# Query projection operands moved from F32R to fp16 high/low pairs, with the value-weight split given its own SBUF tensor

A Trainium2 kernel in raw Bass, reviewed for correctness before it was run.

## The reference

~~~python
import numpy as np
import jax
import jax.numpy as jnp
def _softmax(x, axis=-1):
    return jax.nn.softmax(x, axis=axis)
def _gelu(x):
    return jax.nn.gelu(x, approximate=True)
def _silu(x):
    return jax.nn.silu(x)
def _sigmoid(x):
    return jax.nn.sigmoid(x)
def _layernorm(x, axis=-1, eps=1e-05):
    m = jnp.mean(x, axis=axis, keepdims=True)
    v = jnp.var(x, axis=axis, keepdims=True)
    return (x - m) / jnp.sqrt(v + eps)
def _scatter_add(tgt, idx, src, axis=0):
    return tgt.at[idx].add(src)
def _segment_sum(src, seg, n):
    return jax.ops.segment_sum(src, seg, n)
kernel_name = 'mk_pixart_seq_d1_seqx_r2_67aa4b'
def setup_inputs(seed: int=0):
    np.random.seed(seed)
    _w = jnp.asarray
    def _rec_inputs():
        import jax
        import jax.numpy as jnp
        _rk = jax.random.key(seed)
        x = -0.0003929 + 0.9999 * jax.random.normal(jax.random.fold_in(_rk, 1), (16, 1024, 512), jnp.float32)
        _lenS = 1024 - jax.random.randint(jax.random.fold_in(_rk, 7), (16,), 0, max(1, 1024 // 4) + 1, jnp.int32)
        _lenS2 = 64 - jax.random.randint(jax.random.fold_in(_rk, 8), (16,), 0, max(1, 64 // 4) + 1, jnp.int32)
        _ctx_1024P = jax.random.normal(jax.random.fold_in(_rk, 11), (16, 16, 512), jnp.float32)
        _ctx_1024c = jax.random.dirichlet(jax.random.fold_in(_rk, 511), 0.3 * jnp.ones((16,), jnp.float32), (16, 64))
        _ctx_1024t = jnp.einsum('bsk,bkd->bsd', _ctx_1024c, _ctx_1024P)
        _ctx_1024t = _ctx_1024t * jax.lax.rsqrt(jnp.mean(jnp.square(_ctx_1024t)) + 1e-12) * 0.953939
        ctx_1024 = -1.39393e-06 + 0.999914 * (_ctx_1024t + 0.3 * jax.random.normal(jax.random.fold_in(_rk, 611), (16, 64, 512), jnp.float32))
        cond_1024 = -0.00920427 + 1.00102 * jax.random.normal(jax.random.fold_in(_rk, 12), (16, 512), jnp.float32)
        return (x, ctx_1024, cond_1024)
    x, ctx_1024, cond_1024 = _rec_inputs()
    def _L0_xcond_setup():
        import jax, jax.numpy as jnp
        import numpy as np
        EPS = 1e-05
        def _ada_ln(x, c, W_ss, b_ss):
            mu = jnp.mean(x, axis=-1, keepdims=True)
            var = jnp.mean((x - mu) ** 2, axis=-1, keepdims=True)
            h = (x - mu) / jnp.sqrt(var + EPS)
            ss = jax.nn.silu(c) @ W_ss + b_ss
            scale, bias = jnp.split(ss, 2, axis=-1)
            return (1.0 + scale)[:, None, :] * h + bias[:, None, :]
        key = jax.random.key(seed)
        ks = jax.random.split(key, 12)
        B, Lq, Lkv, H = (8, 1024, 256, 512)
        s = 0.02
        return {'x_q': jax.random.normal(ks[0], (B, Lq, H), jnp.float32), 'x_kv': jax.random.normal(ks[1], (B, Lkv, H), jnp.float32), 't_vec': jax.random.normal(ks[2], (B, H), jnp.float32), 'Wq': jax.random.normal(ks[3], (H, H), jnp.float32) * s, 'bq': jnp.zeros((H,), jnp.float32), 'Wkv': jax.random.normal(ks[4], (H, 2 * H), jnp.float32) * s, 'bkv': jnp.zeros((2 * H,), jnp.float32), 'Wp': jax.random.normal(ks[5], (H, H), jnp.float32) * s, 'bp': jnp.zeros((H,), jnp.float32), 'Wss_q': jax.random.normal(ks[6], (H, 2 * H), jnp.float32) * s, 'bss_q': jnp.zeros((2 * H,), jnp.float32), 'Wss_kv': jax.random.normal(ks[7], (H, 2 * H), jnp.float32) * s, 'bss_kv': jnp.zeros((2 * H,), jnp.float32)}
    _L0_xcond_all = _L0_xcond_setup()
    _L0_xcond_in = {k: v for k, v in _L0_xcond_all.items() if k in ('Wq', 'bq', 'Wkv', 'bkv', 'Wp', 'bp', 'Wss_q', 'bss_q', 'Wss_kv', 'bss_kv')}
    del _L0_xcond_all
    return {'x': x, 'ctx_1024': ctx_1024, 'cond_1024': cond_1024, 'L0_xcond_Wq': _L0_xcond_in['Wq'], 'L0_xcond_bq': _L0_xcond_in['bq'], 'L0_xcond_Wkv': _L0_xcond_in['Wkv'], 'L0_xcond_bkv': _L0_xcond_in['bkv'], 'L0_xcond_Wp': _L0_xcond_in['Wp'], 'L0_xcond_bp': _L0_xcond_in['bp'], 'L0_xcond_Wss_q': _L0_xcond_in['Wss_q'], 'L0_xcond_bss_q': _L0_xcond_in['bss_q'], 'L0_xcond_Wss_kv': _L0_xcond_in['Wss_kv'], 'L0_xcond_bss_kv': _L0_xcond_in['bss_kv']}
def reference(x, ctx_1024, cond_1024, L0_xcond_Wq, L0_xcond_bq, L0_xcond_Wkv, L0_xcond_bkv, L0_xcond_Wp, L0_xcond_bp, L0_xcond_Wss_q, L0_xcond_bss_q, L0_xcond_Wss_kv, L0_xcond_bss_kv):
    import jax
    import jax.numpy as jnp
    def _L0_xcond_ref(x_q, x_kv, t_vec, Wq, bq, Wkv, bkv, Wp, bp, Wss_q, bss_q, Wss_kv, bss_kv):
        import jax, jax.numpy as jnp
        import numpy as np
        EPS = 1e-05
        def _ada_ln(x, c, W_ss, b_ss):
            mu = jnp.mean(x, axis=-1, keepdims=True)
            var = jnp.mean((x - mu) ** 2, axis=-1, keepdims=True)
            h = (x - mu) / jnp.sqrt(var + EPS)
            ss = jax.nn.silu(c) @ W_ss + b_ss
            scale, bias = jnp.split(ss, 2, axis=-1)
            return (1.0 + scale)[:, None, :] * h + bias[:, None, :]
        B, Lq, H = x_q.shape
        Lkv = x_kv.shape[1]
        nh = 16
        dh = H // nh
        xq = _ada_ln(x_q, t_vec, Wss_q, bss_q)
        xkv = _ada_ln(x_kv, t_vec, Wss_kv, bss_kv)
        q = (xq @ Wq + bq).reshape(B, Lq, nh, dh)
        kv = (xkv @ Wkv + bkv).reshape(B, Lkv, 2, nh, dh)
        k = kv[:, :, 0]
        v = kv[:, :, 1]
        scores = jnp.einsum('bqhd,bkhd->bhqk', q, k) / jnp.sqrt(jnp.float32(dh))
        attn = jax.nn.softmax(scores, axis=-1)
        out = jnp.einsum('bhqk,bkhd->bqhd', attn, v).reshape(B, Lq, H)
        return x_q + (out @ Wp + bp)
    x = _L0_xcond_ref(x, ctx_1024, cond_1024, L0_xcond_Wq, L0_xcond_bq, L0_xcond_Wkv, L0_xcond_bkv, L0_xcond_Wp, L0_xcond_bp, L0_xcond_Wss_q, L0_xcond_bss_q, L0_xcond_Wss_kv, L0_xcond_bss_kv)
    return x
_drawn_inputs = setup_inputs
def setup_inputs(seed=0):
    import zlib
    import numpy as np
    out = dict(_drawn_inputs(seed))
    spreads = {'L0_xcond_bq': (0.0, 2.0),
     'L0_xcond_bkv': (0.0, 0.1),
     'L0_xcond_bp': (0.0, 0.1),
     'L0_xcond_bss_q': (0.0, 0.8),
     'L0_xcond_bss_kv': (0.0, 0.341)}
    factors = {'L0_xcond_Wq': 6.191, 'L0_xcond_Wss_q': 8.0}
    for name, (base, spread) in spreads.items():
        noise = np.random.default_rng([zlib.crc32(name.encode()), seed]).standard_normal(out[name].shape)
        drawn = base * np.exp(spread * noise) if base else spread * noise
        out[name] = jnp.asarray(drawn.astype(out[name].dtype))
    for name, factor in factors.items():
        out[name] = (out[name] * factor).astype(out[name].dtype)
    return out
~~~

## The kernel before

This version passed the check below.

Parts that the change does not touch are left out, as marked.

~~~python
from contextlib import ExitStack
import concourse.bass as bass
from concourse import mybir
ALU = mybir.AluOpType
ACT = mybir.ActivationFunctionType
F32 = mybir.dt.float32
F32R = mybir.dt.float32r
F16 = mybir.dt.float16
U32 = mybir.dt.uint32
AX_X = mybir.AxisListType.X
ABSMAX = bass.bass_isa.ReduceOp.absmax
P = 128
EPS = 1e-5
EXPONENT_BITS = 0x7F800000
TOP = 2.0 ** 14
def adaln_cross_attention(nc, x, ctx_in, cond, Wq, bq, Wkv, bkv, Wp, bp, Wss_q, bss_q, Wss_kv, bss_kv, out):
    B, LQ, H = x.shape
    LKV = ctx_in.shape[1]
    DH = 32
    NH = H // DH
    KC = H // P
    PER = LQ // P
    TILE = 4
    UNITS = B * PER
    PAIRS = NH // 2
    HPG = P // DH
    VC = DH + 1
    CT = B * LKV // P
    HALF = NH // 2
    BH = 8
    assert P == 2 * LKV and H == 512 and PER == 2 * TILE and NH == KC * HPG
    with ExitStack() as ctx:
        def sb(name, shape, dt, stack=ctx):
            return stack.enter_context(nc.sbuf_tensor(name, shape, dt))
        def psum(name, shape):
            return ctx.enter_context(nc.psum_tensor(name, shape, F32))
        def sem(name):
            return ctx.enter_context(nc.semaphore(name))
        ps_s = psum("ps_s", [P, 2, 512])
        ps_t = psum("ps_t", [P, 2, 512])
        ps_q = psum("ps_q", [P, 512])
        ps_o = psum("ps_o", [P, 512])
        ps_v = psum("ps_v", [P, 2, 512])
        first_banks = (ps_q, ps_o)
        ident = sb("ident", [P, P], F32)
        wq = sb("wq", [P, KC, H], F32)
        wp_hi = sb("wp_hi", [P, KC, H], F32R)
        wp_lo = sb("wp_lo", [P, KC, H], F32R)
        w_tmp = sb("w_tmp", [P, KC, P], F32)
        w_hi = sb("w_hi", [P, KC, H], F32R)
        w_lo = sb("w_lo", [P, KC, H], F32R)
        with ExitStack() as scratch:
            cx = sb("cx", [P, CT, H], F32, scratch)[:, :, :]
        k16 = sb("k16", [P, B, 2, KC, LKV], F16)
        kb = sb("kb", [P, 2, PAIRS, 2, LKV], F16)
        v_all = sb("v_all", [P, 2, B, PAIRS, DH], F16)
        vb = sb("vb", [P, 2, PAIRS, 2, VC], F16)
        v_scale = sb("v_scale", [P, CT, NH], F32)
        v_inv = sb("v_inv", [P, CT, NH], F32)
        bp_row = sb("bp_row", [P, H], F32)
        ssq = sb("ssq", [P, 2, KC, B], F32)
        bqT = sb("bqT", [P, B, KC], F32)
        one_sc = sb("one_sc", [P, B, KC], F32)
        lim = sb("lim", [P, 8], F32)
        lim_all = sb("lim_all", [P, 8], F32)
        lim_f = sb("lim_f", [P, 2], F32)
        lim_sum = sb("lim_sum", [P, 2], F32)
        qk_scale = sb("qk_scale", [P, 2], F32)
        exp_scale = sb("exp_scale", [P, 1], F32)
        one_half = sb("one_half", [P, 2], F32)
        y = sb("y", [P, 2, H], F32)
        cur_bq = sb("cur_bq", [P, KC], F32)
        cur_sc = sb("cur_sc", [P, KC], F32)
        cur_vs = sb("cur_vs", [P, NH], F32)
        v_scale_b = sb("v_scale_b", [P, B, NH], F32)
        half_neg = sb("half_neg", [P, CT], F32)
        x_in = sb("x_in", [P, 4, H], F32)
        xr = sb("xr", [P, 4, H], F32)
        st = sb("st", [P, 6], F32)
        mv = sb("mv", [P, 2, 2], F32)
        nmv = sb("nmv", [P, 2, 2], F32)
        sign = sb("sign", [P, 2], F32)
        eps = sb("eps", [P, 1], F32)
        veps = sb("veps", [P, 2], F32)
        rstd = sb("rstd", [P, 2], F32)
        xh = sb("xh", [P, 2, H], F32)
        first_rows = sb("first_rows", [P, 2, H], F32)
        pt_hi = sb("pt_hi", [P, PAIRS, P], F16)
        pt_lo = sb("pt_lo", [P, PAIRS, P], F16)
        mx = sb("mx", [P, NH], F32)
        rden = sb("rden", [P, NH], F32)
        rscale = sb("rscale", [P, NH], F32)
        o = sb("o", [P, NH, DH], F32)
        oT_hi = sb("oT_hi", [P, KC, P], F32R)
        oT_lo = sb("oT_lo", [P, KC, P], F32R)
        BSSQ, BSSKV, BQ, BK, BV = 0, 2 * KC, 4 * KC, 5 * KC, 6 * KC
        row_slots = first_rows[:, :, :]
        o_slot = o[:].rearrange("p h d -> p (h d)")
        brow = o_slot[0:7 * KC, 0:P]
        c_row = row_slots[0:B, 0, :]
        v16 = [t[:].rearrange("p g n -> p (g n)").rearrange("p (s n) -> p s n", s=2) for t in (pt_hi, pt_lo)]
        bv_cols = o_slot.rearrange("p (k n) -> p k n", k=KC)
        bias_t = sb("bias_t", [P, 7 * KC], F32)
        c_t = sb("c_t", [P, KC, B], F32)
        silu_t = sb("silu_t", [P, KC, B], F32)
        sig_t = sb("sig_t", [P, KC, B], F32)
        sh_q = sb("sh_q", [P, KC, B], F32)
        sc_kv = sb("sc_kv", [P, KC, B], F32)
        sh_kv = sb("sh_kv", [P, KC, B], F32)
        cst = sb("cst", [P, CT, 6], F32)
        cmv = sb("cmv", [P, CT, 2], F32)
        cveps = sb("cveps", [P, CT], F32)
        crstd = sb("crstd", [P, CT], F32)
        with ExitStack() as scratch:
            raw = sb("raw", [P, 8, KC * H], F32, scratch)
        xT_hi = sb("xT_hi", [P, 2, KC, 512], F32R)
        xT_lo = sb("xT_lo", [P, 2, KC, 512], F32R)
        qs = sb("qs", [P, 2, PAIRS, 512], F16)
        ctx_hi = sb("ctx_hi", [P, 2, KC, 512], F32R)
        with ExitStack() as scratch:
            ctx_lo = sb("ctx_lo", [P, 2, KC, 512], F32R, scratch)
        pr = sb("pr", [P, 2, NH, LKV], F32)
        wk_raw = raw[:, 0, :].rearrange("p (k n) -> p k n", k=KC)
        wv_raw = raw[:, 2, :].rearrange("p (k n) -> p k n", k=KC)
        wss = [raw[:, 4 + 2 * a:6 + 2 * a, :].rearrange("p a n -> p (a n)").rearrange("p (k n) -> p k n", k=KC)
               for a in range(2)]
        mod_rows = [raw[0:B, at, 0:2 * H] for at in (1, 5)]
        TURNED = 3
        turned = [raw[:, 4, H * a:H * (a + 1)] for a in range(TURNED)]
        k32 = [raw[:, 5, 2 * H + H * a:3 * H + H * a] for a in range(2)]
        wv_hi, wv_lo = xT_hi[:, 1], xT_lo[:, 1]
        wk_hi, wk_lo = wp_hi[:, :, :], wp_lo[:, :, :]
        cT_hi = [ctx_hi[:, 0], ctx_hi[:, 1]]
        cT_lo = [ctx_lo[:, 0], ctx_lo[:, 1]]
        squares = wp_lo[:, :, :]
        wp_raw = xr[:, :, :]
        ld_small, ld_ctx, ld_wv, ld_wk, ld_wq, ld_wp, ld_bp = (
            sem(n) for n in ("ld_small", "ld_ctx", "ld_wv", "ld_wk", "ld_wq", "ld_wp", "ld_bp"))
        ld_ss = [sem(f"ld_ss{k}") for k in range(KC)]
        ld_ssq = [sem(f"ld_ssq{k}") for k in range(KC)]
        id_zero, id_ready, zeros_ready, consts_ready, bd_ready = (
            sem(n) for n in ("id_zero", "id_ready", "zeros_ready", "consts_ready", "bd_ready"))
        small_turned, c_copied, c_exp, silu_step, mod_mm, mod_copied, mod_turned, mod_ready = (
            sem(n) for n in ("small_turned", "c_copied", "c_exp", "silu_step", "mod_mm", "mod_copied", "mod_turned",
                             "mod_ready"))
        bq_mm, bq_ready = sem("bq_mm"), sem("bq_ready")
        c_stats, c_mv, c_pool, cx_ready, cx_turned, c_mul, c_mod, cT_hi_done, cT_done = (
            sem(n) for n in ("c_stats", "c_mv", "c_pool", "cx_ready", "cx_turned", "c_mul", "c_mod", "cT_hi_done",
                             "cT_done"))
        wv_hi_done, wv_done, wk_hi_done, wk_done = (
            sem(n) for n in ("wv_hi_done", "wv_done", "wk_hi_done", "wk_done"))
        k_mm, k_ready, v_mm, v_copied, v_max, v_red, v_step, v_scaled, v_hi_done, v_lo_done, v_hi_placed, v_placed = (
            sem(n) for n in ("k_mm", "k_ready", "v_mm", "v_copied", "v_max", "v_red", "v_step", "v_scaled",
                             "v_hi_done", "v_lo_done", "v_hi_placed", "v_placed"))
        squared, lim_done, lim_red, lim_step, k32_done, k_hi_done = (
            sem(n) for n in ("squared", "lim_done", "lim_red", "lim_step", "k32_done", "k_hi_done"))
        wp_hi_done, wp_ready, bv_spread, bv_mm, bias_ready = (
            sem(n) for n in ("wp_hi_done", "wp_ready", "bv_spread", "bv_mm", "bias_ready"))
        x_loaded = [sem(f"x_loaded{i}") for i in range(4)]
        xr_loaded = [sem(f"xr_loaded{i}") for i in range(4)]
        stored = [sem(f"stored{i}") for i in range(4)]
        ln_bn, ln_mv, ln_step, xh_ready, xT_turned, xT_hi_done, xT_done = (
            sem(n) for n in ("ln_bn", "ln_mv", "ln_step", "xh_ready", "xT_turned", "xT_hi_done", "xT_done"))
        sc_staged, w_tmp_done, w_hi_done, w_done = (
            sem(n) for n in ("sc_staged", "w_tmp_done", "w_hi_done", "w_done"))
        bq_staged, q_mm, q_hi_done, q_done = (
            sem(n) for n in ("bq_staged", "q_mm", "q_hi_done", "q_done"))
        kb_dve_done, kb_act_done, vb_done, vs_staged = (
            sem(n) for n in ("kb_dve_done", "kb_act_done", "vb_done", "vs_staged"))
        s_mm, mx_done, sub_done, exp_done, p_turned, pt_hi_done, pt_done = (
            sem(n) for n in ("s_mm", "mx_done", "sub_done", "exp_done", "p_turned", "pt_hi_done", "pt_done"))
        pv_mm, rden_done, rscale_done, o_done, o_turned, oT_hi_done, oT_done = (
            sem(n) for n in ("pv_mm", "rden_done", "rscale_done", "o_done", "o_turned", "oT_hi_done", "oT_done"))
        vs_spread = sem("vs_spread")
        out_mm, xr_ready, y_copied, y_ready = sem("out_mm"), sem("xr_ready"), sem("y_copied"), sem("y_ready")
        SCALED_SC, EXP_SCALED = 7, 10
        x_units = x.rearrange("b (i p) d -> (b i) p d", p=P)
        out_units = out.rearrange("b (i p) d -> (b i) p d", p=P)
        def wait(eng, s, n):
            if not isinstance(n, int) or n > 0:
                eng.wait_ge(s, n)
        def unit(b, off):
            return PER * b + off
# ... lines 184 to 255 left out
        def _(pool):
# ... lines 257 to 279 left out
            def context_lo(n):
                half, m = n // KC, n % KC
                pool.wait_ge(cT_hi_done, n + 1)
                pool.tensor_tensor(cT_lo[half][:, m, :], turned[n % TURNED], cT_hi[half][:, m, :].bitcast(F32),
                                   ALU.subtract).then_inc(cT_done, 1)
            def value_scale(t):
                pool.wait_ge(v_max, t + 1)
# ... lines 287 to 291 left out
                    .then_inc(v_scaled, 1)
            def moments(b, off):
                if not exists(b, off):
                    return
                s = off % 2
                wait(pool, xh_ready, unit(b, off - 1))
                wait(pool, ln_mv, upto(b, off))
                pool.tensor_tensor(nmv[:, s, :], mv[:, s, :], sign[:, :], ALU.mult).then_inc(ln_step, 1)
                wait(pool, ln_step, 3 * unit(b, off) + 1)
                pool.tensor_tensor(veps[:, s:s + 1], nmv[:, s, 1:2], eps[:, :], ALU.add).then_inc(ln_step, 1)
                wait(pool, ln_step, 3 * unit(b, off) + 2)
                pool.tensor_tensor(rstd[:, s:s + 1], veps[:, s:s + 1], half_neg[:, 0:1], ALU.pow)\
                    .then_inc(ln_step, 1)
            def await_moments(b, off):
                if exists(b, off):
                    wait(pool, xT_turned, unit(b, off - 1))
                    wait(pool, ln_step, 3 * upto(b, off))
            def normalise(b, off):
                if exists(b, off):
                    s = off % 2
                    pool.tensor_scalar(xh[:, s, :], x_in[:, off % 4, :], nmv[:, s, 0:1], rstd[:, s:s + 1],
                                       ALU.add, ALU.mult).then_inc(xh_ready, 1)
            def residual(b, off):
                if exists(b, off):
                    s = off % 4
                    wait(pool, bias_ready, 1)
                    wait(pool, xr_loaded[s], 16 * (2 * b + off // 4 + 1))
                    pool.tensor_tensor(xr[:, s, :], xr[:, s, :], bp_row[:, :], ALU.add).then_inc(xr_ready, 1)
            def scaled_wq(b, m):
                if not batch_exists(b):
                    return
                if m == 0:
                    wait(pool, lim_step, SCALED_SC)
                    wait(pool, w_tmp_done, KC * b)
                    pool.tensor_copy(cur_sc[:, :], one_sc[:, b, :]).then_inc(sc_staged, 1)
                    wait(pool, sc_staged, b + 1)
                wait(pool, w_done, KC * b + m)
                if m == 0 and isinstance(b, int) and b == 0:
                    pool.wait_ge(ld_wq, 16)
                pool.tensor_tensor(w_tmp[:, :, :], wq[:, :, m * P:(m + 1) * P],
                                   cur_sc[:, :].unsqueeze(2).to_broadcast([P, KC, P]), ALU.mult)\
                    .then_inc(w_tmp_done, 1)
            def add_rows(b, off):
                if exists(b, off):
                    s = off % 4
                    wait(pool, y_copied, upto(b, off))
                    wait(pool, xr_ready, upto(b, off))
                    pool.tensor_tensor(xr[:, s, :], y[:, off % 2, :], xr[:, s, :], ALU.add).then_inc(y_ready, 1)
            def scaled_wq_lo(b, m):
                if batch_exists(b):
                    wait(pool, w_hi_done, KC * b + m + 1)
                    cols = slice(P * m, P * (m + 1))
                    pool.tensor_tensor(w_lo[:, :, cols], w_tmp[:, :, :], w_hi[:, :, cols].bitcast(F32), ALU.subtract)\
                        .then_inc(w_done, 1)
            def key_lo(n):
                h, m = n // KC, n % KC
                pool.wait_ge(k_hi_done, n + 1)
                pool.tensor_tensor(k16[:, BH * h:BH * (h + 1), 1, m, :], k32[n % 2].rearrange("p (b l) -> p b l", b=BH),
                                   k16[:, BH * h:BH * (h + 1), 0, m, :], ALU.subtract).then_inc(k_ready, 1)
            def limits():
                pool.wait_ge(squared, 2)
                pool.wait_ge(lim_done, 6)
                pool.partition_all_reduce(lim_all[:, :], lim[:, :], P, bass.bass_isa.ReduceOp.max).then_inc(lim_red, 1)
                pool.wait_ge(lim_red, 1)
                pool.tensor_tensor(lim_f[:, :], lim_all[:, 0:2], one_half[:, :], ALU.pow).then_inc(lim_red, 1)
            def step(b, i):
                moments(b, i + 8)
                await_moments(b, i + 8)
                residual(b, i - 3)
                normalise(b, i + 8)
                add_rows(b, i - 4)
                if 2 <= i <= 5:
                    scaled_wq_lo(b + 1, i - 2)
                if 1 <= i <= 4:
                    scaled_wq(b + 1, i - 1)
                if isinstance(b, int) and b == 0 and i in (1, 2):
                    wp_low(i - 1)
            def wp_low(part):
                pool.wait_ge(wp_hi_done, part + 1)
                ks = slice(KC // 2 * part, KC // 2 * (part + 1))
                pool.tensor_tensor(wp_lo[:, ks, :], wp_raw[:, ks, :], wp_hi[:, ks, :].bitcast(F32), ALU.subtract)\
                    .then_inc(wp_ready, 1)
            def prime():
                def layernorm(f):
                    moments(0, f)
                    await_moments(0, f)
                    normalise(0, f)
                for n in range(2 * KC):
                    context_lo(n)
                    if n == KC:
                        limits()
                    if KC < n < KC + 3:
                        scaled_wq(0, n - KC - 1)
                for t in range(CT):
                    value_scale(t)
                    if t > 0:
                        key_lo(t - 1)
                    if t < 6:
                        layernorm(t)
                    if 5 <= t < 7:
                        scaled_wq(0, t - 3)
                layernorm(6)
                layernorm(7)
                key_lo(CT - 1)
            every_step(pool, step, prime)
        @block.scalar
        def _(act):
# ... lines 399 to 405 left out
            act.wait_ge(mod_turned, 1)
            act.copy(wv_hi, wv_raw).then_inc(wv_hi_done, 1)
            def turned_x(b, off):
                if not exists(b, off):
                    return
                s = (off // 4) % 2
                cols = slice(P * (off % 4), P * (off % 4 + 1))
                wait(act, xT_turned, upto(b, off))
                if off % 4 == 0:
                    wait(act, q_mm, unit(b, off - 4))
                act.copy(xT_hi[:, s, :, cols], ps_t[:, 0, :].rearrange("p (k n) -> p k n", k=KC))\
                   .then_inc(xT_hi_done, 1)
            def turned_o(b, off):
# ... lines 419 to 470 left out
            def scaled_wq_hi(b, m):
# ... lines 472 to 474 left out
                wait(act, q_mm, PER * (b - 1) + 4 + m + 1)
                act.copy(w_hi[:, :, m * P:(m + 1) * P], w_tmp[:, :, :]).then_inc(w_hi_done, 1)
            def step(b, i):
                if not (isinstance(b, int) and b == 0 and i == 0):
# ... lines 479 to 571 left out
        def _(dve):
# ... lines 573 to 601 left out
            for t in range(CT):
                if t % (CT // 2) == 0:
                    dve.wait_ge(c_pool, 4 * t // CT + 2)
                dve.tensor_scalar(cx[:, t, :], cx[:, t, :], cmv[:, t, 0:1], crstd[:, t:t + 1],
                                  ALU.subtract, ALU.mult).then_inc(cx_ready, 1)
            def limits():
                dve.wait_ge(mod_ready, 4)
# ... lines 609 to 630 left out
                dve.tensor_scalar(one_sc[:, :, :], one_sc[:, :, :], qk_scale[:, 0:1], None, ALU.mult)\
                   .then_inc(lim_step, 1)
                dve.tensor_tensor(exp_scale[:, :], qk_scale[:, 0:1], qk_scale[:, 1:2], ALU.mult).then_inc(lim_step, 1)
                dve.wait_ge(lim_step, 8)
                dve.reciprocal(exp_scale[:, :], exp_scale[:, :]).then_inc(lim_step, 1)
                dve.wait_ge(lim_step, 9)
                dve.tensor_scalar(exp_scale[:, :], exp_scale[:, :], DH ** -0.5, None, ALU.mult).then_inc(lim_step, 1)
            def keys(n):
                m = n % KC
                dve.wait_ge(k_mm, n + 1)
                wait(dve, k_ready, n - 1)
                dve.tensor_scalar(k32[n % 2], ps_v[:, n % 2, :], bias_t[:, BK + m:BK + m + 1], qk_scale[:, 1:2],
                                  ALU.add, ALU.mult).then_inc(k32_done, 1)
            def value_max(t):
                dve.wait_ge(v_copied, t + 1)
                dve.tensor_reduce(v_inv[:, t, :], row_slots[:, t % 2, :].rearrange("p (h d) -> p h d", d=DH),
                                  AX_X, ALU.max, apply_absolute_value=True).then_inc(v_max, 1)
            def value_power(t):
                dve.wait_ge(v_red, t + 1)
                dve.tensor_scalar(v_scale[:, t, :], v_scale[:, t, :], 1e-30, 1.0 / TOP, ALU.max, ALU.mult)\
                   .then_inc(v_step, 1)
                dve.wait_ge(v_step, 3 * t + 1)
                dve.tensor_scalar(v_scale[:, t, :].bitcast(U32), v_scale[:, t, :].bitcast(U32), EXPONENT_BITS, None,
                                  ALU.bitwise_and).then_inc(v_step, 1)
                dve.wait_ge(v_step, 3 * t + 2)
                dve.reciprocal(v_inv[:, t, :], v_scale[:, t, :]).then_inc(v_step, 1)
            def value_place(t):
                s = t % 2
                dve.wait_ge(v_hi_done, t + 1)
                dve.tensor_tensor(v16[1][:, s, :], row_slots[:, s, :], v16[0][:, s, :], ALU.subtract)\
                   .then_inc(v_lo_done, 1)
                dve.wait_ge(v_lo_done, t + 1)
                place(dve.tensor_copy, 1, t).then_inc(v_placed, 1)
            def stats(b, off):
                if exists(b, off):
                    wait(dve, ln_mv, unit(b, off))
                    wait(dve, x_loaded[off % 4], 16 * (2 * b + off // 4 + 1))
                    dve.bn_stats(st[:, :], x_in[:, off % 4, :]).then_inc(ln_bn, 1)
            def await_stats(b, off):
                if exists(b, off):
                    wait(dve, xh_ready, unit(b, off - 1))
                    wait(dve, ln_bn, upto(b, off))
            def mean_var(b, off):
                if exists(b, off):
                    dve.bn_aggr(mv[:, off % 2, :], st[:, :]).then_inc(ln_mv, 1)
            def turned_x(b, off):
                if not exists(b, off):
                    return
                s = (off // 4) % 2
                cols = slice(P * (off % 4), P * (off % 4 + 1))
                wait(dve, xT_hi_done, upto(b, off))
                dve.tensor_tensor(xT_lo[:, s, :, cols], ps_t[:, 0, :].rearrange("p (k n) -> p k n", k=KC),
                                  xT_hi[:, s, :, cols].bitcast(F32), ALU.subtract).then_inc(xT_done, 1)
            def turned_o(b, off):
                if not exists(b, off):
                    return
                wait(dve, oT_hi_done, upto(b, off))
                dve.tensor_tensor(oT_lo[:, :, :], ps_t[:, bank_o(b, off), :].rearrange("p (k n) -> p k n", k=KC),
                                  oT_hi[:].bitcast(F32), ALU.subtract).then_inc(oT_done, 1)
            def denominators(b, off):
                if exists(b, off):
                    for h in range(2):
                        wait(dve, pv_mm, 2 * unit(b, off) + h + 1)
                        dve.reciprocal(rden[:, HALF * h:HALF * (h + 1)], ps_v[:, h, DH:HALF * VC:VC])\
                           .then_inc(rden_done, 1)
            def weights_o(b, off):
                if exists(b, off):
                    wait(dve, o_done, 2 * unit(b, off))
                    wait(dve, rden_done, 2 * upto(b, off))
                    dve.tensor_tensor(rscale[:, :], rden[:, :], cur_vs[:, :], ALU.mult).then_inc(rscale_done, 1)
            def normalise_o(b, off):
                if not exists(b, off):
                    return
                wait(dve, rscale_done, upto(b, off))
                wait(dve, o_turned, unit(b, off))
                for h in range(2):
                    hs = slice(HALF * h, HALF * (h + 1))
                    dve.tensor_tensor(o[:, hs, :],
                                      ps_v[:, h, 0:HALF * VC].rearrange("p (h c) -> p h c", c=VC)[:, :, 0:DH],
                                      rscale[:, hs].unsqueeze(2).to_broadcast([P, HALF, DH]), ALU.mult)\
                       .then_inc(o_done, 1)
            def key_blocks(b):
                if not batch_exists(b):
                    return
                wait(dve, s_mm, 2 * PER * b)
                for r in range(1, HPG):
                    rows = slice(DH * r, DH * (r + 1))
                    dve.tensor_copy(kb[rows, :, r // 2::2, r % 2, :], k16[rows, b, :, :, :]).then_inc(kb_dve_done, 1)
            def score_max(b, off, h):
                if exists(b, off):
                    wait(dve, s_mm, 2 * unit(b, off) + h + 1)
                    wait(dve, sub_done, 2 * unit(b, off))
                    dve.tensor_reduce(mx[:, HALF * h:HALF * (h + 1)],
                                      ps_s[:, h, :].rearrange("p (h l) -> p h l", l=LKV), AX_X, ALU.max)\
                       .then_inc(mx_done, 1)
            def softmax_shift(b, off):
                if not exists(b, off):
                    return
                wait(dve, p_turned, 2 * unit(b, off - 1))
                for h in range(2):
                    hs = slice(HALF * h, HALF * (h + 1))
                    wait(dve, mx_done, 2 * unit(b, off) + h + 1)
                    dve.tensor_tensor(pr[:, off % 2, hs, :], ps_s[:, h, :].rearrange("p (h l) -> p h l", l=LKV),
                                      mx[:, hs].unsqueeze(2).to_broadcast([P, HALF, LKV]), ALU.subtract)\
                       .then_inc(sub_done, 1)
            def turned_p(b, off, h):
                if not exists(b, off):
                    return
                wait(dve, pt_hi_done, 2 * unit(b, off) + h + 1)
                dve.tensor_tensor(pt_lo[:, 4 * h:4 * h + 4, :], ps_t[:, h, :].rearrange("p (g n) -> p g n", g=4),
                                  pt_hi[:, 4 * h:4 * h + 4, :], ALU.subtract).then_inc(pt_done, 1)
            def query(b, off, bank=ps_q):
                if not exists(b, off):
                    return
                s, m = (off // 4) % 2, off % 4
                wait(dve, q_hi_done, 2 * upto(b, off))
                for pair in range(2):
                    rows, to = slice(64 * pair, 64 * (pair + 1)), slice(64 * (1 - pair), 64 * (2 - pair))
                    dve.scalar_tensor_tensor(out=qs[to, s, 2 * m + pair, :], in0=bank[rows, :],
                                             scalar=cur_bq[rows, m:m + 1], in1=qs[rows, s, 2 * m + pair, :],
                                             op0=ALU.add, op1=ALU.subtract).then_inc(q_done, 1)
            def step(b, i):
                if not (isinstance(b, int) and b == 0 and i == 0):
                    turned_x(b, i + 7)
                stats(b, i + 8)
                await_stats(b, i + 8)
                turned_o(b, i - 3)
                mean_var(b, i + 8)
                if i == 2 and batch_exists(b):
                    wait(dve, rscale_done, unit(b, 0))
                    dve.tensor_copy(cur_vs[:, :], v_scale_b[:, b, :]).then_inc(vs_staged, 1)
                denominators(b, i - 2)
                score_max(b, i, 0)
                if i == 2 and batch_exists(b):
                    wait(dve, vs_staged, b + 1)
                weights_o(b, i - 2)
                score_max(b, i, 1)
                normalise_o(b, i - 2)
                softmax_shift(b, i)
                if i == 7:
                    key_blocks(b + 1)
                turned_p(b, i - 1, 0)
                turned_p(b, i - 1, 1)
                query(b, i + 4)
            def output_bias():
                dve.wait_ge(bv_mm, 1)
                dve.wait_ge(ld_bp, 16)
                dve.tensor_tensor(bp_row[:, :], ps_o[:, :], bp_row[:, :], ALU.add).then_inc(bias_ready, 1)
            def prime():
                def first_wq_lo(m):
                    dve.wait_ge(w_hi_done, m + 1)
                    cols = slice(P * m, P * (m + 1))
                    dve.tensor_tensor(w_lo[:, :, cols], w_tmp[:, :, :], w_hi[:, :, cols].bitcast(F32), ALU.subtract)\
                       .then_inc(w_done, 1)
                def all_stats(f):
                    stats(0, f)
                    await_stats(0, f)
                    mean_var(0, f)
                for n in range(2 * KC):
                    half, k = n // KC, n % KC
                    seg = turned[n % TURNED].rearrange("p (b l) -> p b l", b=BH)
                    sc = sc_kv[:, k, BH * half:BH * (half + 1)].unsqueeze(2).to_broadcast([P, BH, LKV])
                    sh = sh_kv[:, k, BH * half:BH * (half + 1)].unsqueeze(2).to_broadcast([P, BH, LKV])
                    if n == 0:
                        modulation(1)
                        dve.wait_ge(mod_ready, 2)
                    dve.wait_ge(cx_turned, n + 1)
                    wait(dve, cT_done, n - TURNED + 1)
                    dve.tensor_tensor(seg, ps_t[:, n % 2, :].rearrange("p (b l) -> p b l", b=BH), sc, ALU.mult)\
                       .then_inc(c_mul, 1)
                    dve.wait_ge(c_mul, n + 1)
                    dve.tensor_tensor(seg, seg, sh, ALU.add).then_inc(c_mod, 1)
                    if n == 1:
                        limits()
                        dve.wait_ge(wv_hi_done, 1)
                        dve.tensor_tensor(wv_lo, wv_raw, wv_hi.bitcast(F32), ALU.subtract).then_inc(wv_done, 1)
                    if n > KC + 1:
                        first_wq_lo(n - KC - 2)
                    if n == KC + 1:
                        scales()
                    if n == KC:
                        dve.wait_ge(wk_hi_done, 1)
                        dve.tensor_tensor(wk_lo, wk_raw, wk_hi.bitcast(F32), ALU.subtract).then_inc(wk_done, 1)
                dve.wait_ge(bq_mm, KC)
                dve.tensor_tensor(bqT[:].rearrange("p b m -> p m b"),
                                  ps_q[:, 0:KC * B].rearrange("p (m b) -> p m b", b=B),
                                  bias_t[:, BQ:BQ + KC].unsqueeze(2).to_broadcast([P, KC, B]), ALU.add)\
                   .then_inc(bq_ready, 1)
                dve.wait_ge(bq_ready, 1)
                dve.tensor_scalar(bqT[:, :, :], bqT[:, :, :], qk_scale[:, 0:1], None, ALU.mult).then_inc(bq_ready, 1)
                for t in range(CT + 1):
                    if 0 < t < CT:
                        keys(t - 1)
                    if t < CT:
                        value_max(t)
                    if t == 6:
                        first_wq_lo(KC - 2)
                    if t == CT - 1:
                        turned_x(0, KC)
                    if t == CT:
                        query(0, 2, first_banks[0])
                        turned_x(0, KC + 2)
                        query(0, 3, first_banks[1])
                        turned_x(0, KC + 3)
                    if t == CT:
# ... lines 836 to 859 left out
        def _(pe):
# ... lines 861 to 911 left out
            def value_rows(t):
                wait(pe, v_copied, t - 1)
                half, cols = t // 4, slice(P * (t % 4), P * (t % 4 + 1))
                split_product(ps_s[:, t % 2, :], lambda p, k: (
                    (cT_hi, cT_lo)[p[0]][half][:, k, cols], (wv_hi, wv_lo)[p[1]][:, k, :])).then_inc(v_mm, 1)
            def key_rows(n):
                half, m = n // KC, n % KC
# ... lines 919 to 928 left out
            def turn_x(b, off):
                if not exists(b, off):
                    return
                wait(pe, xh_ready, upto(b, off))
                wait(pe, xT_done, unit(b, off))
                wait(pe, pt_done, 2 * unit(b, off - 9) + 1)
                for k in range(KC):
                    last = pe.transpose(ps_t[:, 0, P * k:P * (k + 1)], xh[:, off % 2, P * k:P * (k + 1)], ident[:, :])
                last.then_inc(xT_turned, 1)
            def project(b, off, bank=ps_q, spare=0):
# ... lines 939 to 941 left out
                if m == 0:
                    wait(pe, xT_done, upto(b, off + 3))
                if off % PER < 4:
                    wait(pe, w_done, KC * (b + off // PER) + m + 1)
                wait(pe, q_done, 2 * (unit(b, off) - spare))
                cols = slice(P * m, P * (m + 1))
                n = 0
                for w, xt in ((w_hi, xT_hi), (w_hi, xT_lo), (w_lo, xT_hi)):
                    for k in range(KC):
                        last = pe.matmul(bank[:, :], w[:, k, cols], xt[:, s, k, :], start=(n == 0),
                                         stop=(n == 3 * KC - 1))
                        n += 1
                last.then_inc(q_mm, 1)
            def score(b, off):
                if not exists(b, off):
                    return
                s = (off // 4) % 2
                cols = slice(P * (off % 4), P * (off % 4 + 1))
                if off % 4 == 0:
                    wait(pe, q_done, 2 * upto(b, off + 3))
# ... lines 962 to 964 left out
                for h in range(2):
                    wait(pe, sub_done, 2 * unit(b, off - 1) + h + 1)
                    for g in range(4):
                        pair = 4 * h + g
                        for part in range(2):
                            last = pe.matmul(ps_s[:, h, P * g:P * (g + 1)], qs[:, s, pair, cols],
                                             kb[:, part, pair, :, :].rearrange("p h l -> p (h l)"),
                                             start=(part == 0), stop=(part == 1))
                    last.then_inc(s_mm, 1)
            def turn_p(b, off):
# ... lines 975 to 977 left out
                for h in range(2):
                    if h == 0:
                        wait(pe, xT_done, upto(b, off + 8))
                    if bank_o(b, off - 2) == h:
                        wait(pe, oT_done, unit(b, off - 1))
# ... lines 983 to 1065 left out
_INS = ["x", "ctx_1024", "cond_1024", "L0_xcond_Wq", "L0_xcond_bq", "L0_xcond_Wkv", "L0_xcond_bkv", "L0_xcond_Wp",
        "L0_xcond_bp", "L0_xcond_Wss_q", "L0_xcond_bss_q", "L0_xcond_Wss_kv", "L0_xcond_bss_kv"]
_OUTS = [((16, 1024, 512), "float32")]
def kernel(**inputs):
# ... lines 1070 to 1075 left out
    for name in _INS:
        a = _np.ascontiguousarray(inputs[name])
        arrays[f"in_{name}_dram"] = a
        args.append(nc.dram_tensor(f"in_{name}_dram", a.shape, _mybir.dt.from_np(a.dtype), kind="ExternalInput").ap())
    for i, (shape, dtype) in enumerate(_OUTS):
        dt = _mybir.dt.from_np(_np.dtype(dtype))
        args.append(nc.dram_tensor(f"out_{i}_dram", shape, dt, kind="ExternalOutput").ap())
# ... lines 1083 to 1086 left out
~~~

## The change

The query projection runs as three products of high and low parts. This version stores both operands, the scaled `Wq` (`w_hi`, `w_lo`) and the transposed normalised rows (`xT_hi`, `xT_lo`), in fp16 instead of F32R, halving their SBUF footprint. The value weights used to borrow the second halves of `xT_hi` and `xT_lo` for their F32R split, so they get a dedicated tensor `wv_pair` of the right dtype and size. The three low-part subtractions now read the fp16 high part directly, without a bitcast.

~~~diff
--- before.py
+++ after.py
@@ -46,10 +46,10 @@
         wq = sb("wq", [P, KC, H], F32)
         wp_hi = sb("wp_hi", [P, KC, H], F32R)
         wp_lo = sb("wp_lo", [P, KC, H], F32R)
         w_tmp = sb("w_tmp", [P, KC, P], F32)
-        w_hi = sb("w_hi", [P, KC, H], F32R)
-        w_lo = sb("w_lo", [P, KC, H], F32R)
+        w_hi = sb("w_hi", [P, KC, H], F16)
+        w_lo = sb("w_lo", [P, KC, H], F16)
         with ExitStack() as scratch:
             cx = sb("cx", [P, CT, H], F32, scratch)[:, :, :]
         k16 = sb("k16", [P, B, 2, KC, LKV], F16)
         kb = sb("kb", [P, 2, PAIRS, 2, LKV], F16)
@@ -112,10 +112,11 @@
         cveps = sb("cveps", [P, CT], F32)
         crstd = sb("crstd", [P, CT], F32)
         with ExitStack() as scratch:
             raw = sb("raw", [P, 8, KC * H], F32, scratch)
-        xT_hi = sb("xT_hi", [P, 2, KC, 512], F32R)
-        xT_lo = sb("xT_lo", [P, 2, KC, 512], F32R)
+        xT_hi = sb("xT_hi", [P, 2, KC, 512], F16)
+        xT_lo = sb("xT_lo", [P, 2, KC, 512], F16)
+        wv_pair = sb("wv_pair", [P, 2, KC, H], F32R)
         qs = sb("qs", [P, 2, PAIRS, 512], F16)
         ctx_hi = sb("ctx_hi", [P, 2, KC, 512], F32R)
         with ExitStack() as scratch:
             ctx_lo = sb("ctx_lo", [P, 2, KC, 512], F32R, scratch)
@@ -127,9 +128,9 @@
         mod_rows = [raw[0:B, at, 0:2 * H] for at in (1, 5)]
         TURNED = 3
         turned = [raw[:, 4, H * a:H * (a + 1)] for a in range(TURNED)]
         k32 = [raw[:, 5, 2 * H + H * a:3 * H + H * a] for a in range(2)]
-        wv_hi, wv_lo = xT_hi[:, 1], xT_lo[:, 1]
+        wv_hi, wv_lo = wv_pair[:, 0], wv_pair[:, 1]
         wk_hi, wk_lo = wp_hi[:, :, :], wp_lo[:, :, :]
         cT_hi = [ctx_hi[:, 0], ctx_hi[:, 1]]
         cT_lo = [ctx_lo[:, 0], ctx_lo[:, 1]]
         squares = wp_lo[:, :, :]
@@ -340,9 +341,9 @@
             def scaled_wq_lo(b, m):
                 if batch_exists(b):
                     wait(pool, w_hi_done, KC * b + m + 1)
                     cols = slice(P * m, P * (m + 1))
-                    pool.tensor_tensor(w_lo[:, :, cols], w_tmp[:, :, :], w_hi[:, :, cols].bitcast(F32), ALU.subtract)\
+                    pool.tensor_tensor(w_lo[:, :, cols], w_tmp[:, :, :], w_hi[:, :, cols], ALU.subtract)\
                         .then_inc(w_done, 1)
             def key_lo(n):
                 h, m = n // KC, n % KC
                 pool.wait_ge(k_hi_done, n + 1)
@@ -679,9 +680,9 @@
                 s = (off // 4) % 2
                 cols = slice(P * (off % 4), P * (off % 4 + 1))
                 wait(dve, xT_hi_done, upto(b, off))
                 dve.tensor_tensor(xT_lo[:, s, :, cols], ps_t[:, 0, :].rearrange("p (k n) -> p k n", k=KC),
-                                  xT_hi[:, s, :, cols].bitcast(F32), ALU.subtract).then_inc(xT_done, 1)
+                                  xT_hi[:, s, :, cols], ALU.subtract).then_inc(xT_done, 1)
             def turned_o(b, off):
                 if not exists(b, off):
                     return
                 wait(dve, oT_hi_done, upto(b, off))
@@ -779,9 +780,9 @@
             def prime():
                 def first_wq_lo(m):
                     dve.wait_ge(w_hi_done, m + 1)
                     cols = slice(P * m, P * (m + 1))
-                    dve.tensor_tensor(w_lo[:, :, cols], w_tmp[:, :, :], w_hi[:, :, cols].bitcast(F32), ALU.subtract)\
+                    dve.tensor_tensor(w_lo[:, :, cols], w_tmp[:, :, :], w_hi[:, :, cols], ALU.subtract)\
                        .then_inc(w_done, 1)
                 def all_stats(f):
                     stats(0, f)
                     await_stats(0, f)
~~~

## The check

The check is the build for the chip, then a run in the instruction-level simulator with its race detector on. The run must end, and the outputs must be finite and agree with the reference within bounds. The ways it can end:

A. it passes
B. a data race: two accesses to the same memory (SBUF, PSUM or DRAM) that nothing orders, a PSUM bank conflict among them
C. a semaphore race: a wait that different increments can meet, or an increment or clear that is not ordered with a wait and can change what the wait sees
D. deadlock or hang: instructions wait on each other for ever, whether the build finds the cycle, the simulator stops, or the run times out
E. NaN or inf turns up in an output or on the way
F. wrong values: finite, but they differ from the reference by more than the check allows
G. a read of memory that was never written or still holds another tile's data, or an access out of bounds
H. the build refuses the kernel: no space, an operand or instruction that the hardware rules do not allow, or a check of the builder such as low-precision accumulation
I. the chip stops the program with an error

## The review, before the run

**SBUF layout, the largest risk.** `raw` is opened in a scratch stack that closes at once, so the tensors after it are laid over its 64 KiB. One `raw[:, i, :]` slot is 2048 × 4 = 8 KiB per partition.

- Before: `xT_hi` covered slots 0–1, `xT_lo` 2–3, `qs` 4–5 and `ctx_hi` 6–7. `wv_hi = xT_hi[:, 1]` was slot 1 and `wv_lo = xT_lo[:, 1]` was slot 3. `wv_raw = raw[:, 2, :]` stood clear of both.
- After: `xT_hi` is 2·4·512·2 = 8 KiB, slot 0. `xT_lo` is slot 1. `wv_pair` is 16 KiB from byte 16384, slots 2–3. `qs` and `ctx_hi` do not move.

So `wv_hi = wv_pair[:, 0]` now has exactly the bytes of `wv_raw`, which stayed at slot 2. `act.copy(wv_hi, wv_raw)` becomes an in-place rounding to F32R that destroys the original weights. DVE then waits for `wv_hi_done` and runs `dve.tensor_tensor(wv_lo, wv_raw, wv_hi.bitcast(F32), ALU.subtract)`. Both inputs are the same rounded words, so `wv_lo` is zero everywhere. The product with `wv_lo` in `value_rows` adds nothing, and V is computed from `Wv` rounded to F32R.

**Does anything else catch the overlap?** No. ACT reads and writes the slot in one instruction, DVE is ordered by `wv_hi_done`, and the values are finite and written. Only the comparison with the reference can see it.

**Size of the error.** The three-product scheme only makes sense if F32R keeps about half of the fp32 mantissa, so the rounding is around 1e-4 of each weight. V carries about that relative error, and attention and `Wp` pass it on. The attention branch is roughly 0.2 against a residual of about 1, giving errors of a few 1e-5, with peaks near 1e-4 over 8M outputs. The bound is not shown. The kernel pays for `pt_lo`, `v16[1]`, `oT_lo` and `wp_lo` to remove errors of this same size, which suggests a tight bound.

**Other new overlaps.**
- `xT_hi[:, 0]` and `xT_hi[:, 1]` both lie on `wk_raw`. `xT_hi[:, 0]` already did, so its first write had to be ordered after the `wk_lo` read. Columns for off 4–7 follow on the same engine. Safe.
- `xT_lo[:, 0]` lies on `mod_rows[0]` (slot 1). PE reads that before `mod_turned` reaches 1. ACT waits for that count and later raises `xT_hi_done`, which DVE awaits before writing. Safe.
- `wv_pair` is shared with no later tensor, so `value_rows` can no longer collide with `turned_x`.

**Semaphores.** No wait or increment changes. `w_done`, `xT_done`, `q_mm` and `w_hi_done` count as before. PSUM banks and start/stop flags are unchanged.

**Dtypes.** `project` pairs fp16 with fp16 in all three products and accumulates in fp32 PSUM. Subtracting fp16 from fp32 into fp16 on Pool has a precedent in `key_lo`, and on DVE in `turned_p`. All three bitcasts in the visible code on the converted tensors are gone. `wv_pair[:, 0]` has the shape that `xT_hi[:, 1]` had. Writes go to SBUF, so the PSUM narrow-write rule does not arise.

**fp16 range and precision.** `xh` is normalised, so its magnitude is a few units. The low part resolves about 2^-23 absolute near 1. `w_tmp` is scaled so that q stays within `TOP = 2**14`, which keeps individual weights in the hundreds at most, far from 65504. Low parts near fp16's subnormals err by about 3e-8 absolute. The dropped low-by-low term is about 2^-24. The query path is safe.

**Space.** `w_hi` and `w_lo` save 8 KiB, and the region over `raw` keeps its 64 KiB total. No overflow.

**Least trusted place:** `wv_hi, wv_lo = wv_pair[:, 0], wv_pair[:, 1]` beside the unchanged `wv_raw = raw[:, 2, :]`. The one open question is whether the bound is tighter than a one-sided F32R rounding of `Wv`.

Chances: A 0.27, B 0.04, C 0.01, D 0.01, E 0.01, F 0.62, G 0.01, H 0.02, I 0.01.

Forecast: F

## The result

The version read memory that it had not written, or went out of bounds.

~~~text
RuntimeError: Attempt to read data for sbuf tensor raw (id: 67) accessed memory that's potentially conflicting with
  - wv_pair (line 34, 
~~~

## The repair

A later version passed the same check. Against the failing version:

~~~diff
--- before.py
+++ after.py
@@ -108,34 +108,35 @@
         sc_kv = sb("sc_kv", [P, KC, B], F32)
         sh_kv = sb("sh_kv", [P, KC, B], F32)
         cst = sb("cst", [P, CT, 6], F32)
         cmv = sb("cmv", [P, CT, 2], F32)
         cveps = sb("cveps", [P, CT], F32)
         crstd = sb("crstd", [P, CT], F32)
         with ExitStack() as scratch:
             raw = sb("raw", [P, 8, KC * H], F32, scratch)
         xT_hi = sb("xT_hi", [P, 2, KC, 512], F16)
+        wv_hi_all = sb("wv_hi", [P, KC, H], F32R)
         xT_lo = sb("xT_lo", [P, 2, KC, 512], F16)
-        wv_pair = sb("wv_pair", [P, 2, KC, H], F32R)
+        wv_lo_all = sb("wv_lo", [P, KC, H], F32R)
         qs = sb("qs", [P, 2, PAIRS, 512], F16)
         ctx_hi = sb("ctx_hi", [P, 2, KC, 512], F32R)
         with ExitStack() as scratch:
             ctx_lo = sb("ctx_lo", [P, 2, KC, 512], F32R, scratch)
         pr = sb("pr", [P, 2, NH, LKV], F32)
         wk_raw = raw[:, 0, :].rearrange("p (k n) -> p k n", k=KC)
         wv_raw = raw[:, 2, :].rearrange("p (k n) -> p k n", k=KC)
         wss = [raw[:, 4 + 2 * a:6 + 2 * a, :].rearrange("p a n -> p (a n)").rearrange("p (k n) -> p k n", k=KC)
                for a in range(2)]
         mod_rows = [raw[0:B, at, 0:2 * H] for at in (1, 5)]
         TURNED = 3
         turned = [raw[:, 4, H * a:H * (a + 1)] for a in range(TURNED)]
         k32 = [raw[:, 5, 2 * H + H * a:3 * H + H * a] for a in range(2)]
-        wv_hi, wv_lo = wv_pair[:, 0], wv_pair[:, 1]
+        wv_hi, wv_lo = wv_hi_all[:, :, :], wv_lo_all[:, :, :]
         wk_hi, wk_lo = wp_hi[:, :, :], wp_lo[:, :, :]
         cT_hi = [ctx_hi[:, 0], ctx_hi[:, 1]]
         cT_lo = [ctx_lo[:, 0], ctx_lo[:, 1]]
         squares = wp_lo[:, :, :]
         wp_raw = xr[:, :, :]
         ld_small, ld_ctx, ld_wv, ld_wk, ld_wq, ld_wp, ld_bp = (
             sem(n) for n in ("ld_small", "ld_ctx", "ld_wv", "ld_wk", "ld_wq", "ld_wp", "ld_bp"))
         ld_ss = [sem(f"ld_ss{k}") for k in range(KC)]
         ld_ssq = [sem(f"ld_ssq{k}") for k in range(KC)]
~~~

## Why

**The fault.** `raw` is allocated in a scratch stack that closes at once. The tensors declared after it take its bytes again, while views of `raw` stay in use. One slot `raw[:, i, :]` is 2048 fp32 values, or 8 KiB per partition.

Before the change `xT_hi` (16 KiB) lay on slots 0–1 and `xT_lo` (16 KiB) on slots 2–3. So `wv_hi = xT_hi[:, 1]` was slot 1 and `wv_lo = xT_lo[:, 1]` was slot 3. `wv_raw = raw[:, 2, :]` lay under neither.

The change halves `xT_hi` and `xT_lo` to 8 KiB each, slots 0 and 1. The new line `wv_pair = sb("wv_pair", [P, 2, KC, H], F32R)` then takes slots 2–3. With `wv_hi, wv_lo = wv_pair[:, 0], wv_pair[:, 1]`, the high part lies exactly on `wv_raw`.

**Order of events.**
1. ACT waits for `mod_turned` and runs `act.copy(wv_hi, wv_raw).then_inc(wv_hi_done, 1)`. It reads slot 2 as `raw` and writes the same bytes as `wv_pair`.
2. DVE passes `dve.wait_ge(wv_hi_done, 1)` and runs `dve.tensor_tensor(wv_lo, wv_raw, wv_hi.bitcast(F32), ALU.subtract)`. It reads slot 2 through `raw`, but `wv_pair` wrote those bytes last.

That fits the message: a read "for sbuf tensor raw" touches memory "potentially conflicting with" `wv_pair`. Among the printed views of `raw`, only `wv_raw` falls in slots 2–3. The semaphores order the two instructions correctly; the trouble is whose data the bytes hold.

**The repair.** `wv_pair` is split into `wv_hi_all` and `wv_lo_all`, 8 KiB each. They are declared alternately with the `xT` tensors:
- `xT_hi` in slot 0
- `wv_hi` in slot 1
- `xT_lo` in slot 2
- `wv_lo` in slot 3

The value-weight parts are back at their old addresses, and the high copy no longer lands on `wv_raw`. DVE again subtracts from the original weights.

This cures the fault, because the source survives until its second reader. Slot 1 also holds `mod_rows[0]`; the write of `wv_hi` there still comes after ACT's wait on `mod_turned`, as before the change. `xT_lo` now covers slot 2. In the printed code DVE computes `wv_lo` in the first `prime` loop and first reaches `turned_x` in the later one, on the same engine.

The new declarations, the removed `wv_pair` and the new alias line all belong to the repair; no line of it is unrelated. What matters for this fault is keeping `wv_hi` off slot 2. Other slots have readers of their own: `wk_raw` in slot 0 is still read at `n == KC`, after `wv_lo` is written at `n == 1`. No other order was run.

**Not settled.** The message is cut off and names no instruction. The DVE subtraction is the read that follows from code order; that the ACT copy itself was refused is not excluded. The simulator stopped there, so the failing version's output error was never measured.

## On a chip

By the code, yes: the copy would overwrite the raw weights with their rounded form, both inputs of the subtraction would be the same words, and `wv_lo` would be zero, so V would silently lose its low correction. No run shows how large the output error would be or whether it would exceed the bound, and nothing shown says a chip would raise an error.

## The review in hindsight

The review found the cause. It worked out the slots, saw that `wv_hi` "has exactly the bytes of `wv_raw`", and followed the copy to the DVE subtraction that rereads them. It then chose F and gave G 0.01.

The step that went wrong was: "Does anything else catch the overlap? No. ... the values are finite and written. Only the comparison with the reference can see it." That assumed written bytes are acceptable to the simulator whoever wrote them. It did not ask which tensor owned them at the read.

Here the simulator refused a read whose bytes belong to another tensor. The operands show the case: the copy's destination is a view of `wv_pair`, and the subtraction after it reads those bytes through `raw` as well, a different and already released tensor. The same test passes the older layout, where no other tensor had been written over `wv_raw` before its last read. Such a refusal comes at the read, long before outputs are compared, so the estimate of error size and the doubt about the bound could not decide the first failure.

## What to carry to other kernels

When a tensor in a region that reuses released memory changes dtype or size, recompute its byte range and that of every tensor declared after it, and set each against every old view still in use. For each overlap, list the old view's last read and the new tensor's first write; the read must come first, and a semaphore that orders them the other way round does not help. In this simulator a DVE read through the old name, ordered after the new tensor's write, is refused on the spot, even when the bytes are finite and written, so forecast that refusal before any error in the values.
